# A change to a kernel

A Trainium2 kernel in Tile for eight cores. Each change is traced through the code before it is run; then its result is given, and at the end why.

## The inputs

From the reference program:

~~~python
kernel_name = 'mk_xattn_seq_d1_seqx_r2_03d48e'
~~~

The reference program's inputs, by name, type and shape, before any split over the cores:

~~~text
x: bfloat16 [4, 1024, 1024]
ctx_2048: bfloat16 [4, 1601, 1024]
mask_Bx1xSxS2_ff0: bfloat16 [4, 1, 1024, 1601]
L0_xattn_Wq: bfloat16 [1024, 1024]
L0_xattn_bq: bfloat16 [1024]
L0_xattn_Wk: bfloat16 [1024, 256]
L0_xattn_bk: bfloat16 [256]
L0_xattn_Wv: bfloat16 [1024, 256]
L0_xattn_bv: bfloat16 [256]
L0_xattn_Wo: bfloat16 [1024, 1024]
L0_xattn_bo: bfloat16 [1024]
L0_xattn_gamma: bfloat16 [1024]
L0_xattn_beta: bfloat16 [1024]
~~~

## The kernel

This version passes the check below.

~~~python
from contextlib import ExitStack
from concourse import bass, mybir
from concourse.libnrt import PhysicalAddress, logical_to_physical_core_id
from concourse.kernels.custom_comms.mesh import tile_mesh_allgather_device
from concourse.masks import make_identity
from concourse.replica_groups import get_dma_mask_from_physical
F32 = mybir.dt.float32
BF16 = mybir.dt.bfloat16
AF = mybir.ActivationFunctionType
ALU = mybir.AluOpType
P = 128
S = 1601
NS = 13
H = 1024
LB = 4
EPS = 1e-6
NARMS = 128
PB = 22
PB2 = 17
SCALE = 32 ** -0.5
RZ_LO, RZ_HI = 1e-30, 1e20
MASK_OFF, MASK_LO, MASK_HI = -300.0, -60.0, 20.0
def input_shard_spec():
    return {
        "x": (("core_a", "core_b"), "hbm", None),
        "ctx_2048": (("core_a", "core_b"), None, None),
        "mask_Bx1xSxS2_ff0": (("core_a", "core_b"), None, "hbm", None),
    }
def rows(s):
    return min(P, S - s * P)
def kernel(tc, ins, outs):
    nc = tc.nc
    x = ins["x"][0]
    ctx = ins["ctx_2048"][0]
    mask = ins["mask_Bx1xSxS2_ff0"][0, 0]
    wq, wk, wv, wo = (ins["L0_xattn_W" + c] for c in "qkvo")
    bq, bk, bv, bo = (ins["L0_xattn_b" + c] for c in "qkvo")
    gamma, beta = ins["L0_xattn_gamma"], ins["L0_xattn_beta"]
    out = outs[0]
    outer = ExitStack()
    es = ExitStack()
    with outer:
        const = outer.enter_context(tc.sbuf_pool(name="const", bufs=1))
        late = outer.enter_context(ExitStack())
        ec = es.enter_context
        outer.push(es)
        two = ec(tc.sbuf_pool(name="two", bufs=2))
        four = ec(tc.sbuf_pool(name="four", bufs=4))
        pp = ec(tc.sbuf_pool(name="pp", bufs=PB))
        ps_s = ec(tc.psum_pool(name="ps_s", bufs=3))
        ps_m = ec(tc.psum_pool(name="ps_m", bufs=1))
        x_sb = const.tile([P, LB, H], BF16, name="x_sb")
        wqp = const.tile([P, 2, 8, 4, P], BF16, name="wqp")
        wk_sb = const.tile([P, 8, 256], BF16, name="wk_sb")
        wv_sb = const.tile([P, 8, 256], BF16, name="wv_sb")
        brow = const.tile([10, P], BF16, name="brow")
        bvb = const.tile([P, 256], BF16, name="bvb")
        ctxT = const.tile([P, 8, NS * P], BF16, name="ctxT")
        KT = const.tile([P, 2, NS * P], BF16, name="KT")
        V = const.tile([P, NS + 1, 8, 34], BF16, name="V")
        vlast = const.tile([16, 2, 16, 34], BF16, name="vlast")
        klast = const.tile([P, 2, 64], BF16, name="klast")
        kpat = const.tile([P, 68], BF16, name="kpat")
        biasc = const.tile([P, 10], F32, name="biasc")
        mhalf = const.tile([P, 1], F32, name="mhalf")
        epst = const.tile([P, 1], F32, name="epst")
        rzall = const.tile([P, LB, 32], F32, name="rzall")
        mok = const.tile([P, 2, LB, 2], F32, name="mok")
        mcnt = const.tile([P, 3, LB, 2], F32, name="mcnt")
        ones = const.tile([P, 1], BF16, name="ones")
        okm = const.tile([P, 2 * LB * 32 + 4 * LB], F32, name="okm")
        flags = const.tile([1, 8, 16], F32, name="flags")
        ident = const.tile([P, P], BF16, name="ident")
        blocks = [(i * P, P) for i in range(LB)]
        NB = len(blocks)
        recv = [nc.dram_tensor(f"recv{i}", [8, n, H], BF16) for i, (_, n) in enumerate(blocks)]
        cc = ec(tc.collective(replica_groups=[list(range(8))], shared_outs=[r[:] for r in recv] + [flags[:]], sems=NB + 7))
        ec(tc.manual_schedule())
        early = ExitStack()
        outer.push(early)
        pp2 = early.enter_context(tc.sbuf_pool(name="pp2", bufs=PB2, side="right"))
        ps2 = ExitStack()
        outer.push(ps2)
        ps_x = [ps2.enter_context(tc.psum_pool(name="ps_x", bufs=1))]
        x_r = x.rearrange("(b p) h -> p b h", p=P)
        wq_r = wq[:, :].rearrange("(k p) n -> p k n", p=P)
        wk_r = wk[:, :].rearrange("(k p) n -> p k n", p=P)
        wv_r = wv[:, :].rearrange("(k p) n -> p k n", p=P)
        wo_r = wo[:, :].rearrange("(k p) n -> p k n", p=P)
        ld = nc.sync.dma_start
        ctx_nat = {}
        mask_nat = {}
        wq_st = {}
        def load_ctx(s):
            t = pp2.tile([P, H], BF16, name="q")
            ctx_nat[s] = t
            n = rows(s)
            ld(out=t[:n, :], in_=ctx[s * P : s * P + n, :])
        def load_mask(lb):
            t = two.tile([P, S], BF16, name="maskn")
            mask_nat[lb] = t
            ld(out=t[:], in_=mask[lb * P : (lb + 1) * P, :])
        def load_x(lb):
            ld(out=x_sb[:, lb, :], in_=x_r[:, lb, :])
        def load_wq(c, i):
            t = pp2.tile([P, H], BF16, name="q")
            wq_st[c, i] = t
            ld(out=t[:].rearrange("p (k n) -> p k n", k=2), in_=wq_r[:, 2 * i : 2 * i + 2, c * 512 : c * 512 + 512])
        def perm_wq(c, k, op):
            op(wqp[:, c, k].rearrange("p g (j d) -> p g j d", j=4), wq_st[c, k // 2][:, (k % 2) * 512 : (k % 2) * 512 + 512].rearrange("p (j g d) -> p g j d", j=4, g=4))
        ld(out=brow[0:4, :].rearrange("g (j d) -> g j d", j=4), in_=bq[0:512].rearrange("(j g d) -> g j d", j=4, g=4))
        ld(out=brow[4:8, :].rearrange("g (j d) -> g j d", j=4), in_=bq[512:1024].rearrange("(j g d) -> g j d", j=4, g=4))
        ld(out=brow[8:10, :], in_=bk[:].rearrange("(c n) -> c n", c=2))
        load_ctx(0)
        ld(out=wk_sb[:], in_=wk_r)
        load_x(0)
        for i in range(4):
            load_wq(0, i)
        load_ctx(1)
        load_mask(0)
        load_ctx(2)
        load_ctx(3)
        load_ctx(4)
        ld(out=bvb[:], in_=bv[None, :].to_broadcast([P, 256]))
        ld(out=wv_sb[:], in_=wv_r)
        for s in range(5, 9):
            load_ctx(s)
        load_x(1)
        for i in range(4):
            load_wq(1, i)
        warm = pp.tile([P, 2, 512], BF16, name="p")[:, 0, :]
        nc.vector.memset(warm, 0.0)
        make_identity(nc, ident[:])
        nc.vector.memset(V[:, :, :, 32:33], 1.0)
        nc.vector.memset(mhalf[:], -0.5)
        nc.vector.memset(ones[:], 1.0)
        nc.vector.memset(epst[:], EPS)
        nc.gpsimd.memset(kpat[:], 0.0)
        for j in range(4):
            nc.gpsimd.memset(kpat[32 * j : 32 * j + 32, :].rearrange("p (g w) -> p g w", w=17)[:, :, 4 * j : 4 * j + 1], 1.0)
        for c in range(2):
            nc.gpsimd.tensor_copy(vlast[:, c, :, 32:33], ident[:16, :16, None])
        xT = {}
        QT = {}
        emT = {}
        onat = {}
        flip = [0]
        now = [-1]
        def misc(shape, dt):
            flip[0] ^= 1
            pool = ps_x[0] if ps_x and flip[0] else ps_m
            return pool.tile(shape, dt, name="m")
        def chunks(n, cost, fn):
            return [(cost, lambda i=i: fn(i)) for i in range(n)]
        def warmup(n):
            t = ps_s.tile([P, 2, 512], F32, name="s")
            for i in range(n):
                nc.tensor.matmul(t[:, i % 2, :], warm[:, 0:P], warm, start=True, stop=True)
        def bias_item():
            t = misc([P, 10], BF16)
            nc.tensor.transpose(t[:], brow[:], ident[:10, :10])
            nc.vector.tensor_copy(biasc[:], t[:])
        def xt_item(lb, op=nc.vector.tensor_copy):
            def f(i):
                t = misc([P, 8, P], BF16)
                for k in range(8):
                    nc.tensor.transpose(t[:, k, :], x_sb[:, lb, k * P : (k + 1) * P], ident[:])
                xT[lb] = four.tile([P, 8, P], BF16, name="xT")
                op(xT[lb][:], t[:])
            return chunks(1, 1024, f)
        def ct_item(s, op=nc.vector.tensor_copy):
            def f(i):
                n = rows(s)
                t = misc([P, 8, P], BF16)
                src = ctx_nat.pop(s)
                for k in range(8):
                    nc.tensor.transpose(t[:, k, :n], src[:n, k * P : (k + 1) * P], ident[:n, :n])
                op(ctxT[:, :, s * P : s * P + n], t[:, :, :n])
            return chunks(1, 1024, f)
        def q_item(lb, c):
            st = {}
            def f(i):
                if i == 0:
                    st["t"] = misc([P, 4, P], F32)
                t = st["t"]
                for k in (2 * i, 2 * i + 1):
                    for g in range(4):
                        nc.tensor.matmul(t[:, g, :], wqp[:, c, k, g, :], xT[lb][:, k, :], start=(g == 0 and k == 0), stop=(g == 3 and k == 7))
                if i == 3:
                    q = two.tile([P, 4, P], BF16, name="QT", bufs=3)
                    QT[lb, c] = q
                    nc.vector.tensor_tensor(q[:], t[:], biasc[:, 4 * c : 4 * c + 4, None].to_broadcast([P, 4, P]), ALU.add)
            return chunks(4, 1024, f)
        def qg_item(lb, c, g):
            def f(i):
                t = misc([P, P], F32)
                for k in range(8):
                    nc.tensor.matmul(t[:], wqp[:, c, k, g, :], xT[lb][:, k, :], start=k == 0, stop=k == 7)
                if g == 0:
                    QT[lb, c] = two.tile([P, 4, P], BF16, name="QT", bufs=3)
                nc.vector.tensor_scalar(QT[lb, c][:, g, :], t[:], biasc[:, 4 * c + g : 4 * c + g + 1], None, ALU.add)
            return chunks(1, 1024, f)
        def k_item(ss, c):
            st = {}
            def f(i):
                if i == 0:
                    st["t"] = misc([P, 4, P], F32)
                t = st["t"]
                s = ss[i]
                n = rows(s)
                for k in range(8):
                    nc.tensor.matmul(t[:, i, :n], wk_sb[:, k, c * P : (c + 1) * P], ctxT[:, k, s * P : s * P + n], start=(i == 0 and k == 0), stop=(i == len(ss) - 1 and k == 7))
                if i == len(ss) - 1:
                    w = sum(rows(a) for a in ss)
                    nc.vector.tensor_scalar(KT[:, c, ss[0] * P : ss[0] * P + w], t[:].rearrange("p a b -> p (a b)")[:, 0:w], biasc[:, 8 + c : 9 + c], None, ALU.add)
                    if ss[-1] == NS - 1:
                        nc.vector.tensor_tensor(klast[:, c, :], kpat[:, 0:64], KT[:, c, S - 1 : S].to_broadcast([P, 64]), ALU.mult)
            return chunks(len(ss), 1024, f)
        v_done = {}
        def v_item(ss, c):
            st = {}
            def f(i):
                if i == 0:
                    st["t"] = misc([P, 4, P], F32)
                t = st["t"]
                s = ss[i]
                n = rows(s)
                for k in range(8):
                    nc.tensor.matmul(t[:n, i, :], ctxT[:, k, s * P : s * P + n], wv_sb[:, k, c * P : (c + 1) * P], start=(i == 0 and k == 0), stop=(i == len(ss) - 1 and k == 7))
                if i == len(ss) - 1:
                    m = len(ss)
                    nc.vector.tensor_tensor(
                        V[:n, ss[0] : ss[0] + m, 4 * c : 4 * c + 4, 0:32],
                        t[:n, 0:m, :].rearrange("p a (h d) -> p a h d", h=4),
                        bvb[:n, None, c * P : (c + 1) * P].to_broadcast([n, m, P]).rearrange("p a (h d) -> p a h d", h=4),
                        ALU.add,
                    )
                    v_done.update({(x, c): now[0] for x in ss if x != NS - 1})
            return chunks(len(ss), 1024, f)
        def vtail_item(c):
            def f(i):
                t = misc([P, 2, P], F32)
                c0 = c * P
                for k in range(8):
                    nc.tensor.matmul(t[64:128, 0, 0:64], ctxT[:, k, S - 65 : S - 1], wv_sb[:, k, c0 + 64 : c0 + 128], start=k == 0, stop=k == 7)
                for k in range(8):
                    nc.tensor.matmul(t[:16, 1, :], ctxT[:, k, S - 1 : S].to_broadcast([P, 16]), wv_sb[:, k, c0 : c0 + P], start=k == 0, stop=k == 7)
                nc.vector.tensor_tensor(
                    V[64:128, NS, 4 * c + 2 : 4 * c + 4, 0:32],
                    t[64:128, 0, 0:64].rearrange("p (h d) -> p h d", h=2),
                    bvb[64:128, c0 + 64 : c0 + 128].rearrange("p (h d) -> p h d", h=2),
                    ALU.add,
                )
                row = two.tile([16, P], BF16, name="vrow", bufs=1)
                nc.vector.tensor_tensor(row[:], t[:16, 1, :], bvb[:16, c0 : c0 + P], ALU.add)
                nc.vector.tensor_tensor(
                    vlast[:, c, :, 0:32].rearrange("p (j g) d -> p j g d", g=4),
                    row[:].rearrange("p (j d) -> p j d", j=4)[:, :, None, :].to_broadcast([16, 4, 4, 32]),
                    ident[:16, :16].rearrange("p (j g) -> p j g", g=4)[:, :, :, None].to_broadcast([16, 4, 4, 32]),
                    ALU.mult,
                )
                v_done[NS - 1, c] = now[0]
            return chunks(1, 1536, f)
        def m_item(lb, half):
            def f(i):
                if half == 0:
                    emT[lb] = four.tile([P, NS + 1, P], BF16, name="emT")
                t = misc([P, 8, P], BF16)
                mk = mask_nat[lb]
                for i in range(8 if half == 0 else 4):
                    s0 = (8 * half + i) * P
                    nc.tensor.transpose(t[:, i, :], mk[:, s0 : s0 + P], ident[:])
                if half == 1:
                    nc.tensor.transpose(t[0:64, 4, :], mk[:, S - 65 : S - 1], ident[:])
                    nc.tensor.transpose(t[64:128, 4, :], mk[:, S - 65 : S - 1], ident[:])
                    nc.tensor.transpose(t[:, 5, :], mk[:, S - 1 : S].to_broadcast([P, P]), ident[:])
                n = 8 if half == 0 else 6
                nc.scalar.activation(emT[lb][:, 8 * half : 8 * half + n, :], t[:, 0:n, :], AF.Exp)
            return chunks(1, 1024 if half == 0 else 896, f)
        def mask_range(lb, i):
            hf, kind = divmod(i, 3)
            m = mask_nat[lb][:, hf * 801 : min(S, hf * 801 + 801)]
            d = two.tile([P, 801], BF16, name="mscr", bufs=1)[:, 0 : min(801, S - hf * 801)]
            acc = mcnt[:, kind, lb, hf : hf + 1]
            if kind == 0:
                nc.vector.tensor_scalar(d, m, MASK_LO, 0.0, ALU.is_lt, ALU.add, accum_out=acc)
            elif kind == 1:
                nc.vector.tensor_scalar(d, m, MASK_OFF, 0.0, ALU.is_le, ALU.add, accum_out=acc)
            else:
                nc.vector.tensor_scalar(d, m, MASK_HI, 0.0, ALU.is_gt, ALU.add, accum_out=acc)
        def mask_ok():
            nc.vector.tensor_tensor(mok[:, 0], mcnt[:, 0], mcnt[:, 1], ALU.is_equal)
            nc.vector.tensor_scalar(mok[:, 1], mcnt[:, 2], 0.0, None, ALU.is_equal)
        phases = [(lb, c) for c in range(2) for lb in range(LB)]
        steps = [(ph, s) for ph in range(8) for s in range(NS)]
        NT = len(steps)
        first = [ph * NS for ph in range(8)]
        s_ps = {}
        p_sb = {}
        def scores(t):
            ph, s = steps[t]
            lb, c = phases[ph]
            n = rows(s)
            tl = [ps_s.tile([P, 2, 512], F32, name="s") for _ in range(2)]
            if s == NS - 1:
                for j in range(4):
                    r = slice(32 * j, 32 * j + 32)
                    o = slice(64 * (j // 2), 64 * (j // 2) + 64)
                    nc.tensor.matmul(tl[0][o, j % 2, :], KT[r, c, S - 65 : S - 1], QT[lb, c][r].rearrange("p g l -> p (g l)"), start=True, stop=True)
                for g in range(4):
                    nc.tensor.matmul(tl[1][:16, 0, 0:P], klast[:, c, 16 * g : 16 * g + 16], QT[lb, c][:, g, :], start=g == 0, stop=g == 3)
                s_ps[t] = tl
                return
            for j in range(4):
                r = slice(32 * j, 32 * j + 32)
                nc.tensor.matmul(tl[j // 2][:n, j % 2, :], KT[r, c, s * P : s * P + n], QT[lb, c][r].rearrange("p g l -> p (g l)"), start=True, stop=True)
            s_ps[t] = tl
        def expo(t, h):
            ph, s = steps[t]
            n = rows(s)
            pool = pp2 if (t < NS and h == 1) else pp
            p = pool.tile([P, 8, P], BF16, name="q" if pool is pp2 else "p")
            p_sb[t, h] = p
            if s == NS - 1:
                if h == 0:
                    nc.scalar.activation(p[:].rearrange("p a l -> p (a l)"), s_ps[t][0][:].rearrange("p a l -> p (a l)"), AF.Exp, scale=SCALE)
                else:
                    nc.scalar.activation(p[:16, 0, :], s_ps[t][1][:16, 0, 0:P], AF.Exp, scale=SCALE)
                return
            nc.scalar.activation(p[:n].rearrange("p a l -> p (a l)"), s_ps[t][h][:n].rearrange("p a l -> p (a l)"), AF.Exp, scale=SCALE)
        def on_pool(t, h):
            return h == 1 and t < NT - 6 and steps[t][1] != NS - 1 and (t < 13 or t % 2 == 1)
        def mult(t, h):
            ph, s = steps[t]
            lb = phases[ph][0]
            n = rows(s)
            p = p_sb[t, h]
            eng = nc.gpsimd if on_pool(t, h) else nc.vector
            if s == NS - 1:
                if h == 0:
                    eng.tensor_tensor(p[:], p[:], emT[lb][:, s, None, :].to_broadcast([P, 8, P]), ALU.mult)
                else:
                    eng.tensor_tensor(p[:16, 0, :], p[:16, 0, :], emT[lb][:16, NS, :], ALU.mult)
                return
            eng.tensor_tensor(p[:n], p[:n], emT[lb][:n, s, None, :].to_broadcast([n, 8, P]), ALU.mult)
        av_ps = {}
        av_done = {}
        def av_chunk(ph, h, t):
            lb, c = phases[ph]
            s = steps[t][1]
            n = rows(s)
            if s == 0:
                pool = ps_m if (ph, h) == (7, 1) else av_pool[0]
                av_ps[ph, h] = pool.tile([P, 8, 33], F32, name="m")
            a = av_ps[ph, h]
            if s == NS - 1:
                p = p_sb[t, 0]
                q = p_sb[t, 1]
                if h == 1:
                    p_sb.pop((t, 0))
                    p_sb.pop((t, 1))
                o = slice(64 * h, 64 * h + 64)
                for i in range(8):
                    nc.tensor.matmul(a[:, i, :], p[o, i, :], V[o, s + h, 4 * c + 2 * h + i // 4, 0:33], start=False, stop=False)
                nc.tensor.matmul(a[:], q[:16, 0, :], vlast[:, c, 8 * h : 8 * h + 8, 0:33], start=False, stop=True)
            else:
                p = p_sb.pop((t, h))
                for i in range(8):
                    nc.tensor.matmul(a[:, i, :], p[:n, i, :], V[:n, s, 4 * c + 2 * h + i // 4, 0:33], start=(s == 0 and i == 0), stop=False)
            if s == NS - 1:
                if lb not in onat:
                    onat[lb] = four.tile([P, 32, 32], BF16, name="onat")
                h0 = 16 * c + 8 * h
                rz = rzall[:, lb, h0 : h0 + 8, None]
                nc.vector.reciprocal(rz, a[:, :, 32:33])
                nc.vector.tensor_tensor(onat[lb][:, h0 : h0 + 8, :], a[:, :, 0:32], rz.to_broadcast([P, 8, 32]), ALU.mult)
                av_done[ph, h] = now[0]
        oT = {}
        yt = {}
        stt = {}
        L = {}
        def open_late():
            early.close()
            L["one"] = lp = late.enter_context(tc.sbuf_pool(name="late", bufs=1, side="right"))
            L["two"] = late.enter_context(tc.sbuf_pool(name="late2", bufs=2, side="right"))
            for nm, shape in (("wo", [P, 8, H]), ("bo", [P, H]), ("ga", [P, H]), ("be", [P, H])):
                L[nm] = lp.tile(shape, BF16, name="l_" + nm)
            ld(out=L["wo"][:], in_=wo_r)
            for nm, src in (("bo", bo), ("ga", gamma), ("be", beta)):
                ld(out=L[nm][:], in_=src[None, :].to_broadcast([P, H]))
        def ot_part(lb, k0, k1, t, op):
            if lb not in oT:
                oT[lb] = L["two"].tile([P, 8, P], BF16, name="oT", bufs=3)
            o = onat[lb][:].rearrange("p h d -> p (h d)")
            for k in range(k0, k1):
                nc.tensor.transpose(t[:, k - k0, :], o[:, k * P : (k + 1) * P], ident[:])
            op(oT[lb][:, k0:k1, :], t[:, 0 : k1 - k0, :])
        def ot_item(lb, k0, k1):
            return chunks(1, 128 * (k1 - k0), lambda i: ot_part(lb, k0, k1, misc([P, 8, P], BF16), nc.vector.tensor_copy))
        def xb_pre(lb):
            yt[lb] = two.tile([P, H], F32, name="yt", bufs=1)
            nc.gpsimd.tensor_tensor(yt[lb][:], x_sb[:, lb, :], L["bo"][:], ALU.add)
        def op_item(lb, hf):
            st = {}
            cs = slice(hf * 512, hf * 512 + 512)
            def f(i):
                if i == 0:
                    st["t"] = misc([P, 512], F32)
                t = st["t"]
                for k in (2 * i, 2 * i + 1):
                    nc.tensor.matmul(t[:], oT[lb][:, k, :], L["wo"][:, k, cs], start=k == 0, stop=k == 7)
                if i == 3:
                    if hf == 0:
                        stt[lb] = two.tile([P, 2, 6], F32, name="stt")
                    nc.vector.tensor_tensor(yt[lb][:, cs], t[:], yt[lb][:, cs], ALU.add)
                    nc.vector.bn_stats(stt[lb][:, hf, :], yt[lb][:, cs])
                    if hf == 1:
                        finish(lb)
            return chunks(4, 1024, f)
        yc = {}
        def pre_item(hf):
            lb = LB - 1
            st = {}
            cs = slice(hf * 512, hf * 512 + 512)
            def f(i):
                if i == 0:
                    st["t"] = misc([P, 512], F32)
                t = st["t"]
                if i == 0:
                    nc.tensor.matmul(t[:], ident[:], x_sb[:, lb, cs], start=True, stop=False)
                    nc.tensor.matmul(t[:], ident[:], L["bo"][:, cs], start=False, stop=False)
                else:
                    for k in (2 * i - 2, 2 * i - 1):
                        nc.tensor.matmul(t[:], oT[lb][:, k, :], L["wo"][:, k, cs], start=False, stop=k == 3)
                if i == 2:
                    if hf == 0:
                        yc["hi"] = L["one"].tile([P, H], BF16, name="ychi")
                        yc["lo"] = L["one"].tile([P, H], BF16, name="yclo")
                    nc.vector.tensor_copy(yc["hi"][:, cs], t[:])
                    nc.vector.tensor_tensor(yc["lo"][:, cs], t[:], yc["hi"][:, cs], ALU.subtract)
            return chunks(3, 1024, f)
        def yc_add(o, hf):
            cs = slice(hf * 512, hf * 512 + 512)
            nc.tensor.matmul(o, ident[:], yc["hi"][:, cs], start=True, stop=False)
            nc.tensor.matmul(o, ident[:], yc["lo"][:, cs], start=False, stop=False)
        def moments(lb):
            mv = two.tile([P, 2], F32, name="mv")
            nc.vector.bn_aggr(mv[:], stt[lb][:].rearrange("p a b -> p (a b)"))
            ve = two.tile([P, 1], F32, name="ve")
            nc.vector.tensor_scalar(ve[:], mv[:, 1:2], EPS, None, ALU.add)
            rs = two.tile([P, 1], F32, name="rs")
            nc.gpsimd.tensor_tensor(rs[:], ve[:], mhalf[:], ALU.pow)
            return mv, rs
        dveq = []
        def finish(lb):
            y = yt[lb]
            ob = L["two"].tile([P, H], BF16, name="ob")
            st = {}
            def mom():
                st["m"] = moments(lb)
            def center(cs):
                nc.vector.scalar_tensor_tensor(y[:, cs], y[:, cs], st["m"][0][:, 0:1], L["ga"][:, cs], ALU.subtract, ALU.mult)
            def shift(cs):
                nc.vector.scalar_tensor_tensor(ob[:, cs], y[:, cs], st["m"][1][:, 0:1], L["be"][:, cs], ALU.mult, ALU.add)
            dveq.append(mom)
            for f in (center, shift):
                for cs in (slice(0, 512), slice(512, 1024)):
                    dveq.append(lambda f=f, cs=cs: f(cs))
            dveq.append(lambda: gather(lb, ob))
        def gather(blk, ob):
            r0, n = blocks[blk]
            last = blk == NB - 1
            for arm in tc.SwitchCoreId([mybir.EngineType.Pool, mybir.EngineType.SP], n=NARMS):
                rank = arm.logical % 8
                first_id = arm.logical - rank
                phys = [logical_to_physical_core_id(first_id + r, arm.node_id_4, trn_type="TRN2") for r in range(8)]
                masks = [get_dma_mask_from_physical(phys[r], phys[0]) for r in range(8)]
                if rank == 0:
                    nc.sync.dma_start(out=out[0, r0 : r0 + n, :], in_=ob[:n])
                    if blk == 0:
                        cc.wait_entry_barrier(synchronizes=[recv[blk][:]])
                    if not last:
                        total = sum(bin(m).count("1") for m in masks[1:])
                        cc.wait_inc(cc.sems[blk], total, acquire=[recv[blk][:]])
                    for r in range(1, 8):
                        if last:
                            cc.wait_inc(cc.sems[blk + r - 1], bin(masks[r]).count("1"), acquire=[recv[blk][r]])
                        b = (r % 2) * 512 + r0
                        nc.sync.dma_start(out=out[r // 2, b : b + n, :], in_=recv[blk][r])
                else:
                    to = PhysicalAddress.from_phys(phys[0])
                    sem = cc.sems[blk + rank - 1 if last else blk]
                    cc.remote_dma(recv[blk][rank], ob[:n], remote_sem=sem, pid=to.pnc, routing_id=to.rid, dma_engine_mask=masks[rank])
        def true_max_path():
            with ExitStack() as fs:
                fe = fs.enter_context
                sb = fe(tc.sbuf_pool(name="f_sb", bufs=2))
                psa = fe(tc.psum_pool(name="f_psa", bufs=4))
                psb = fe(tc.psum_pool(name="f_psb", bufs=2))
                fe(tc.manual_schedule())
                mine = nc.dram_tensor("f_mine", [LB * P, H], BF16)
                every = nc.dram_tensor("f_every", [8 * LB * P, H], BF16)
                for lb in range(LB):
                    mk = sb.tile([P, S], BF16, name="mk")
                    nc.sync.dma_start(out=mk[:], in_=mask[lb * P : (lb + 1) * P, :])
                    t = psa.tile([P, 8, P], BF16, name="pa")
                    for k in range(8):
                        nc.tensor.transpose(t[:, k, :], x_sb[:, lb, k * P : (k + 1) * P], ident[:])
                    xt = sb.tile([P, 8, P], BF16, name="xt")
                    nc.vector.tensor_copy(xt[:], t[:])
                    on = sb.tile([P, 32, 32], BF16, name="on")
                    for c in range(2):
                        t = psa.tile([P, 4, P], F32, name="pa")
                        for g in range(4):
                            for k in range(8):
                                nc.tensor.matmul(t[:, g, :], wqp[:, c, k, g, :], xt[:, k, :], start=(g == 0 and k == 0), stop=(g == 3 and k == 7))
                        q = sb.tile([P, 4, P], BF16, name="q")
                        nc.vector.tensor_tensor(q[:], t[:], biasc[:, 4 * c : 4 * c + 4, None].to_broadcast([P, 4, P]), ALU.add)
                        for j in range(4):
                            for g in range(4):
                                r = slice(32 * j, 32 * j + 32)
                                sc = sb.tile([P, S], F32, name="sc")
                                for s0 in range(0, S, 512):
                                    n = min(512, S - s0)
                                    t = psa.tile([P, 512], F32, name="pa")
                                    nc.tensor.matmul(t[:, :n], q[r, g, :], KT[r, c, s0 : s0 + n], start=True, stop=True)
                                    nc.vector.scalar_tensor_tensor(sc[:, s0 : s0 + n], t[:, :n], SCALE, mk[:, s0 : s0 + n], ALU.mult, ALU.add)
                                top = sb.tile([P, 1], F32, name="top")
                                nc.vector.tensor_reduce(top[:], sc[:], mybir.AxisListType.X, ALU.max, negate=True)
                                pr = sb.tile([P, S], BF16, name="pr")
                                nc.scalar.activation(pr[:], sc[:], AF.Exp, bias=top[:])
                                pT = sb.tile([P, NS, P], BF16, name="pT")
                                for ss in (range(0, 8), range(8, NS)):
                                    t = psa.tile([P, 8, P], BF16, name="pa")
                                    for i, s in enumerate(ss):
                                        n = rows(s)
                                        nc.tensor.transpose(t[:n, i, :], pr[:, s * P : s * P + n], ident[:])
                                        nc.vector.tensor_copy(pT[:n, s, :], t[:n, i, :])
                                a = psb.tile([P, 33], F32, name="pb")
                                for s in range(NS):
                                    n = rows(s)
                                    nc.tensor.matmul(a[:], pT[:n, s, :], V[:n, s, 4 * c + j, 0:33], start=s == 0, stop=s == NS - 1)
                                rz = sb.tile([P, 1], F32, name="rz")
                                nc.vector.reciprocal(rz[:], a[:, 32:33])
                                nc.vector.tensor_scalar(on[:, 16 * c + 4 * j + g, :], a[:, 0:32], rz[:], None, ALU.mult)
                    t = psa.tile([P, 8, P], BF16, name="pa")
                    for k in range(8):
                        nc.tensor.transpose(t[:, k, :], on[:].rearrange("p h d -> p (h d)")[:, k * P : (k + 1) * P], ident[:])
                    ot = sb.tile([P, 8, P], BF16, name="ot")
                    nc.vector.tensor_copy(ot[:], t[:])
                    y = sb.tile([P, H], F32, name="y")
                    st = sb.tile([P, 2, 6], F32, name="st")
                    nc.vector.tensor_tensor(y[:], x_sb[:, lb, :], L["bo"][:], ALU.add)
                    for hf in range(2):
                        cs = slice(hf * 512, hf * 512 + 512)
                        t = psa.tile([P, 512], F32, name="pa")
                        for k in range(8):
                            nc.tensor.matmul(t[:], ot[:, k, :], L["wo"][:, k, cs], start=k == 0, stop=k == 7)
                        nc.vector.tensor_tensor(y[:, cs], t[:], y[:, cs], ALU.add)
                        nc.vector.bn_stats(st[:, hf, :], y[:, cs])
                    mv = sb.tile([P, 2], F32, name="mv")
                    nc.vector.bn_aggr(mv[:], st[:].rearrange("p a b -> p (a b)"))
                    rs = sb.tile([P, 1], F32, name="rs")
                    nc.vector.tensor_scalar(rs[:], mv[:, 1:2], EPS, None, ALU.add)
                    nc.gpsimd.tensor_tensor(rs[:], rs[:], mhalf[:], ALU.pow)
                    nc.vector.scalar_tensor_tensor(y[:], y[:], mv[:, 0:1], L["ga"][:], ALU.subtract, ALU.mult)
                    ob = sb.tile([P, H], BF16, name="ob")
                    nc.vector.scalar_tensor_tensor(ob[:], y[:], rs[:, 0:1], L["be"][:], ALU.mult, ALU.add)
                    nc.sync.dma_start(out=mine[lb * P : (lb + 1) * P, :], in_=ob[:])
                tile_mesh_allgather_device(tc, every[:], mine[:], replica_groups=[list(range(8))])
                nc.sync.dma_start(out=out[:, :, :].rearrange("b l h -> (b l) h"), in_=every[:])
        NZ = LB * 32
        fl = {}
        def check_z(c0, c1):
            z = rzall[:].rearrange("p a h -> p (a h)")[:, c0:c1]
            nc.gpsimd.tensor_scalar(okm[:, c0:c1], z, RZ_LO, None, ALU.is_ge)
            nc.gpsimd.tensor_scalar(okm[:, NZ + c0 : NZ + c1], z, RZ_HI, None, ALU.is_le)
        def check_early():
            check_z(0, NZ - 16)
            nc.gpsimd.tensor_copy(okm[:, 2 * NZ :], mok[:].rearrange("p a b c -> p (a b c)"))
        def check_last():
            check_z(NZ - 16, NZ)
            okr = okm[:, 0 : 2 * NZ].rearrange("p (a z) -> p a z", a=2)
            ok = const.tile([P, 2], F32, name="oke")
            fl["ok"] = ok
            nc.vector.tensor_reduce(ok[:, 0:1], okr[:, :, 0 : NZ - 16], mybir.AxisListType.XY, ALU.min)
            nc.vector.tensor_reduce(ok[:, 1:2], okm[:, 2 * NZ :], mybir.AxisListType.X, ALU.min)
            okr = okm[:, 0 : 2 * NZ].rearrange("p (a z) -> p a z", a=2)
            okl = const.tile([P, 1], F32, name="okl")
            nc.vector.tensor_reduce(okl[:], okr[:, :, NZ - 16 : NZ], mybir.AxisListType.XY, ALU.min)
            nc.vector.tensor_tensor(okl[:], okl[:], fl["ok"][:, 0:1], ALU.mult)
            okb = const.tile([P, 1], BF16, name="okb")
            nc.vector.tensor_tensor(okb[:], okl[:], fl["ok"][:, 1:2], ALU.mult)
            fl["okb"] = okb
        def send_flag():
            t = ps_m.tile([1, 1], F32, name="m")
            nc.tensor.matmul(t[:], fl["okb"][:], ones[:], start=True, stop=True)
            mine = const.tile([1, 16], F32, name="mine")
            nc.vector.tensor_copy(mine[:], t[:].to_broadcast([1, 16]))
            cc.remote_dma_broadcast_einops(flags[:], mine[:], remote_sem=cc.sems[NB + 6], repeat="R p f -> S p R f")
        def recv_flag():
            cc.wait_inc(cc.sems[NB + 6], 16, acquire=[flags[:]])
            low = const.tile([1, 1], F32, name="low")
            nc.vector.tensor_reduce(low[:], flags[:, :, 0], mybir.AxisListType.X, ALU.min)
            bad = const.tile([1, 1], mybir.dt.int32, name="bad")
            nc.vector.tensor_scalar(bad[:], low[:], float(P), None, ALU.is_lt)
            return bad
        def run(item):
            for _, f in item:
                f()
        warmup(10)
        bias_item()
        run(ct_item(0))
        run(k_item([0], 0))
        run(xt_item(0))
        for k in range(8):
            perm_wq(0, k, nc.vector.tensor_copy if k % 2 == 0 else nc.scalar.copy)
        run(q_item(0, 0))
        scores(0)
        work = []
        def add(e, d, item, ready=None):
            work.append([e, d, item, ready])
        for t in range(11):
            add(t, t + 1 if t < 4 else t, k_item([t + 2], 0))
            if t + 3 < NS:
                add(t, t + 1 if t < 4 else t, ct_item(t + 3))
            if t == 4:
                add(t, t + 1, xt_item(1))
            if t in (5, 6, 8, 9):
                add(t, t + 1, qg_item(1, 0, (5, 6, 8, 9).index(t)))
        add(11, 12, m_item(1, 0))
        add(11, 13, m_item(1, 1))
        for ss in ((0, 1), (2, 3), (4, 5), (6, 7), (8, 9), (10, 11), (12,)):
            add(11, 99, v_item(ss, 0))
        add(11, 99, vtail_item(0))
        add(16, 23, xt_item(2))
        add(17, 24, q_item(2, 0))
        add(22, 25, m_item(2, 0))
        add(22, 26, m_item(2, 1))
        quads = [(0, 1, 2, 3), (4, 5, 6, 7), (8, 9, 10, 11), (12,)]
        add(26, 40, k_item(quads[0], 1))
        add(27, 36, xt_item(3))
        add(27, 37, q_item(3, 0))
        add(27, 40, k_item(quads[1], 1))
        add(34, 38, m_item(3, 0))
        add(34, 39, m_item(3, 1))
        add(28, 45, k_item(quads[2], 1))
        add(28, 48, k_item(quads[3], 1))
        add(36, 50, q_item(0, 1))
        for q4 in quads:
            add(36, 62, v_item(q4, 1))
        add(36, 62, vtail_item(1))
        add(54, 63, q_item(1, 1))
        def done(ph):
            return lambda: av_done.get((ph, 1), 999) < now[0]
        add(60, 76, q_item(2, 1))
        add(65, 999, ot_item(0, 0, 8), done(4))
        add(65, 999, op_item(0, 0), done(4))
        add(65, 999, op_item(0, 1), done(4))
        add(73, 89, q_item(3, 1))
        add(74, 999, ot_item(3, 0, 4))
        add(74, 999, pre_item(0))
        add(74, 999, pre_item(1))
        add(78, 999, ot_item(1, 0, 8), done(5))
        add(78, 999, op_item(1, 0), done(5))
        add(78, 999, op_item(1, 1), done(5))
        add(91, 999, ot_item(2, 0, 8), done(6))
        add(91, 999, op_item(2, 0), lambda: done(6)() and not dveq)
        add(91, 999, op_item(2, 1), done(6))
        av = [(ph, h, ph * NS + s) for ph in range(8) for h in range(2) for s in range(NS) if (ph, h) != (7, 1)]
        av7 = [(7, 1, 7 * NS + s) for s in range(NS)]
        side = {}
        def at(t, f, *a):
            side.setdefault(t, []).append((f, a))
        for s in range(9, NS):
            at(s - 8, load_ctx, s)
        for i in range(6):
            at(12 + i, mask_range, 0, i)
        at(4, load_mask, 1)
        for i in range(8):
            at(14 + i, perm_wq, 1, i, nc.vector.tensor_copy)
        at(12, load_x, 2)
        at(12, load_x, 3)
        for i in range(6):
            at(21 + i, mask_range, 1, i)
        at(18, load_mask, 2)
        for i in range(6):
            at(31 + i, mask_range, 2, i)
        at(28, load_mask, 3)
        for i in range(6):
            at(44 + i, mask_range, 3, i)
        at(51, mask_ok)
        at(NT - 4, check_early)
        for t, lb in ((63, 0), (76, 1), (90, 2)):
            at(t, xb_pre, lb)
        av_pool = []
        AV_START = 12
        def v_ok(a, t):
            return v_done.get((steps[a[2]][1], phases[a[0]][1]), 999) < t
        def av_ready(a, t):
            ph, h, ta = a
            lag = 4 if on_pool(ta, h) else 3 - (h == 0 and steps[ta][1] != NS - 1)
            if t >= NT - 6:
                lag = 2
            return t >= AV_START and ta + lag <= t and v_ok(a, t) and (ta != first[ph] or (ph, h) == (7, 1) or max(av_done.values(), default=-1) < t)
        def run_av(t, n):
            used = 0
            while av and n > 0 and av_ready(av[0], t):
                if not av_pool:
                    ps2.close()
                    ps_x.clear()
                    av_pool.append(ec(tc.psum_pool(name="ps_a", bufs=1)))
                av_chunk(*av.pop(0))
                used += 264
                n -= 1
            while av7 and n > 0 and not work and av_ready(av7[0], t):
                av_chunk(*av7.pop(0))
                used += 264
                n -= 1
            return used
        def step_work(t, budget):
            now[0] = t
            for f, a in side.get(t, ()):
                f(*a)
            ended = 0
            for _ in range(2 if t >= first[7] else 1):
                if dveq:
                    dveq.pop(0)()
            backlog = len(p_sb)
            eager = t >= first[6] and (not work or not av or av[0][0] < 7)
            left = budget - run_av(t, 7 if eager else 2 if backlog < 18 or t >= first[7] else 3 if backlog < 26 else 4)
            while work:
                e, d, item, ready = work[0]
                late_ = any(w[1] <= t for w in work)
                if not late_ and (e > t or left < 512 or (ready and not ready()) or ended >= (3 if ps_x else 1)):
                    break
                c, f = item.pop(0)
                f()
                left -= c
                if not item:
                    work.pop(0)
                    ended += 1
            if left > 264:
                run_av(t, int(left // 264))
        def p_room(t, h):
            cap = PB - 1
            while sum(1 for k in p_sb if not (k[0] < NS and k[1] == 1)) >= cap and not (t < NS and h == 1):
                if av and v_ok(av[0], 998):
                    if not av_pool:
                        run_av(t, 1)
                    else:
                        av_chunk(*av.pop(0))
                else:
                    run(work.pop(0)[2])
        now[0] = 0
        for f, a in side.pop(0, ()):
            f(*a)
        expo(0, 0)
        run(ct_item(1))
        expo(0, 1)
        run(m_item(0, 0))
        run(k_item([1], 0))
        scores(1)
        run(m_item(0, 1))
        run(ct_item(2))
        mult(0, 0)
        for t in range(1, NT):
            if t == 40:
                open_late()
            p_room(t, 0)
            expo(t, 0)
            mult(t - 1, 1)
            step_work(t, 2200)
            if t + 1 < NT:
                scores(t + 1)
            p_room(t, 1)
            expo(t, 1)
            mult(t, 0)
        mult(NT - 1, 1)
        lb = LB - 1
        while work or dveq:
            while dveq:
                dveq.pop(0)()
            if work:
                run(work.pop(0)[2])
        sq = two.tile([P, 1], F32, name="sq")
        nc.scalar.activation(sq[:], epst[:], AF.Sqrt)
        both = ps_s.tile([P, 2, 512], F32, name="s")
        yp = [both[:, 0, :]]
        spare = both[:, 1, :]
        yc_add(yp[0], 0)
        def dummy(n):
            for _ in range(n):
                nc.tensor.matmul(spare, ident[:], x_sb[:, 0, 0:512], start=True, stop=True)
        dummy(2)
        while len(av) > 1:
            av_chunk(*av.pop(0))
        dummy(2)
        while av:
            av_chunk(*av.pop(0))
        yp.append(ps_s.tile([P, 2, 512], F32, name="s")[:, 0, :])
        yc_add(yp[1], 1)
        while len(av7) > 1:
            av_chunk(*av7.pop(0))
        stt[lb] = two.tile([P, 2, 6], F32, name="stt")
        fresh = ps_s.tile([P, 2, 8, P], BF16, name="s")
        for k0 in (4, 6):
            ot_part(lb, k0, k0 + 2, fresh[:, (k0 - 4) // 2], nc.scalar.copy)
            if av7:
                av_chunk(*av7.pop(0))
            for hf in range(2):
                for k in (k0, k0 + 1):
                    nc.tensor.matmul(yp[hf], oT[lb][:, k, :], L["wo"][:, k, hf * 512 : hf * 512 + 512], start=False, stop=k == 7)
                if k0 == 6:
                    nc.vector.bn_stats(stt[lb][:, hf, :], yp[hf])
        mv = two.tile([P, 2], F32, name="mv")
        nc.vector.bn_aggr(mv[:], stt[lb][:].rearrange("p a b -> p (a b)"))
        sd = two.tile([P, 1], F32, name="sd")
        nc.scalar.activation(sd[:], mv[:, 1:2], AF.Sqrt, bias=epst[:])
        rs = two.tile([P, 1], F32, name="rs")
        nc.vector.reciprocal(rs[:], sd[:])
        nm = two.tile([P, 1], F32, name="nm")
        nc.vector.scalar_tensor_tensor(nm[:], mv[:, 0:1], -1.0, rs[:], ALU.mult, ALU.mult)
        ob = L["two"].tile([P, H], BF16, name="ob")
        nn = L["two"].tile([P, H], BF16, name="oT", bufs=3)
        y = two.tile([P, H], F32, name="yt", bufs=1)
        A, B, C = slice(0, 512), slice(512, 768), slice(768, 1024)
        nc.scalar.activation(nn[:, C], yp[1][:, 256:512], AF.Identity, scale=rs[:, 0:1], bias=nm[:, 0:1])
        nc.scalar.activation(nn[:, B], yp[1][:, 0:256], AF.Identity, scale=rs[:, 0:1], bias=nm[:, 0:1])
        nc.gpsimd.tensor_tensor(nn[:, C], nn[:, C], L["ga"][:, C], ALU.mult)
        nc.gpsimd.tensor_tensor(ob[:, C], nn[:, C], L["be"][:, C], ALU.add)
        nc.vector.scalar_tensor_tensor(y[:, A], yp[0], mv[:, 0:1], L["ga"][:, A], ALU.subtract, ALU.mult)
        nc.vector.scalar_tensor_tensor(ob[:, A], y[:, A], rs[:, 0:1], L["be"][:, A], ALU.mult, ALU.add)
        nc.vector.tensor_tensor(nn[:, B], nn[:, B], L["ga"][:, B], ALU.mult)
        nc.vector.tensor_tensor(ob[:, B], nn[:, B], L["be"][:, B], ALU.add)
        check_last()
        gather(NB - 1, ob)
        send_flag()
        bad = recv_flag()
        es.close()
        unsafe = nc.values_load(bad[0:1, 0:1], min_val=0, max_val=1, skip_runtime_bounds_check_because="the comparison yields 0 or 1")
        with tc.If(unsafe != 0, preferred_fallthrough_block=False):
            true_max_path()
~~~

## The check

Each version is built for the chip and then run in the instruction-level simulator with its race detector on. The run must end, and the outputs must be finite and agree with the reference within bounds. A version can fail by a data race, a semaphore race, a deadlock, NaN or inf, wrong values, a read of memory that it has not written, or a refusal by the build. The simulator fills memory that was never written with NaN and refuses most reads of bytes that still belong to an earlier tile. Tile gives a tile its slot at its first write; tiles of one tag take their slots in the order in which the code first writes them, while other ready work may be reordered; a deadlock over slots is found when the kernel is built.

## Change 1, to the kernel above

~~~diff
--- before.py
+++ after.py
@@ -702,7 +702,7 @@
             lag = 4 if on_pool(ta, h) else 3 - (h == 0 and steps[ta][1] != NS - 1)
             if t >= NT - 6:
                 lag = 2
-            return t >= AV_START and ta + lag <= t and v_ok(a, t) and (ta != first[ph] or (ph, h) == (7, 1) or max(av_done.values(), default=-1) < t)
+            return t >= AV_START and ta + lag <= t and v_ok(a, t) and (ta != first[ph] or (ph, h) == (7, 1) or max(av_done.values(), default=-1) < t - 1)
         def run_av(t, n):
             used = 0
             while av and n > 0 and av_ready(av[0], t):
~~~

### Trace

1. The diff has one hunk. In `av_ready`, the test on the first chunk of an attention group goes from `max(av_done.values(), default=-1) < t` to `< t - 1`. It directly touches no tile, shape or semaphore. It moves the step at which the trace emits a new group's chunk 0 (tag "m" in `ps_a`, bufs=1), and with it everything gated by `done(ph)`.

2. Does the condition ever block for good? `av_done` holds the step of the last finished group, so the test turns true two steps later instead of one. `default=-1` gives -1 < t-1 for t>=12. The tail's `while len(av) > 1` ignores readiness. Nothing blocks in the trace itself.

3. Can the p slots run out? `p_room` counts live tiles against `PB - 1` = 21 and forces `av_chunk` without `av_ready`. Early in the kernel the forced chunk is the oldest one, long since multiplied. `open_late` at t=40 closes the pool of the `pp2` tiles of phase 0. The c=0 V items, entered at e=11, finish near t=20, and group (0,1) drains at up to 4 chunks a step. One extra step per group leaves it well before 40. This closes.

4. The fixed-time entries in `side` do not move with the groups. Among them is `for t, lb in ((63, 0), (76, 1), (90, 2)): at(t, xb_pre, lb)`. `xb_pre` writes `yt[lb] = two.tile([P, H], F32, name="yt", bufs=1)` on gpsimd. There is one slot, so `yt[1]` waits until the last reader of `yt[0]`. Those readers are the `center` and `shift` entries of `finish(0)`, emitted through `dveq`, one per step before t=91. Are they emitted in time?

5. Passing version, phase 4 (t=52..64). The (4,0) chunk at t=64 has s=12, so its lag is 3 and it runs at 67. `av_done[4,0]=67` lets (4,1) start at 68. The work head is then `ot_item(0,0,8)`, gated by `done(4)`, so leftover budget goes to chunks. Backlog is between 18 and 25, so 3 chunks cost 792, and `int(1408 // 264)` = 5 more follow, 8 in all. The other 5 run at 69, so `av_done[4,1]=69` and `done(4)` holds at 70.

6. The output work follows. At 70, `ot_item` ends, and `ended >= 1` stops the step. Backlog is about 11, so 2 chunks cost 528 and leave 1672, which admits two 1024 chunks a step. `op_item(0,0)` takes 71 and 72, and `op_item(0,1)` takes 73 and 74. `finish(0)` queues at 74, after that step's `dveq` pop. `mom` is emitted at 75, the centers at 76 and 77, the shifts at 78 and 79. Thus `nc.gpsimd.tensor_tensor(rs[:], ve[:], mhalf[:], ALU.pow)` stands on gpsimd at 75, ahead of `xb_pre(1)` at 76. The shifts on vector already have their `rs`, so they finish, `yt[0]` is freed and `xb_pre(1)` proceeds. The margin is one step.

7. Changed version. (4,0) still ends at 67, since its last chunk is bound by lag and the step's spare budget lets it catch up. At 68 the test is 67 < 67, false. At 69 it is true: 8 chunks run, and 5 more at 70. `done(4)` holds at 71, where `ot_item` runs. The op items take 72 to 75, backlog staying below 18, and `finish(0)` queues at 75. `mom` is popped at 76.

8. What comes first within step 76? `step_work` runs `for f, a in side.get(t, ()): f(*a)` before `dveq.pop(0)()`. So `xb_pre(1)` is emitted on gpsimd ahead of the lb=0 `pow`. `yt[1]` needs the slot of `yt[0]`. That is freed after the shifts, which read `st["m"][1]`, the `rs` written by that `pow`. The `pow` sits behind `xb_pre(1)` on gpsimd, whose queue the Trainium skill describes as strict FIFO. This closes a cycle: xb_pre(1), slot, shift(0), pow(0), xb_pre(1).

9. Could the scheduler lift `pow` over `xb_pre(1)`? `ec(tc.manual_schedule())` encloses this code, which points to emission in the written order; its body is not printed. The (90, 2) entry is a later place of the same kind and has more slack: `mom` for lb=1 need only precede step 90. It is not met first.

10. PSUM bufs, V and mask tiles keep their order, and no arithmetic or operand changed. Here, races or wrong values do not arise from the later emission alone. The forecast is a deadlock over the `yt` slot, found when the kernel is built; the only doubt is reordering under `manual_schedule`.

Verdict before the run: it deadlocks (chance of passing: 12 in 100).

### Result

The version deadlocked.

~~~text
concourse.bass_interp.DeadlockException: Deadlock detected!
Tile yt_3468 (needed by I-3469, InstTensorTensor from kernel.py::402) is waiting for a slot of tag 'yt' (without tag= or offset=, a tile's tag is its name) of pool 'two' (bufs=1); all of that tag's slots are held by yt_3063.
Tile m_3913 (needed by I-3914, InstMatmult from kernel.py::430) is waiting for a slot of tag 'm' (without tag= or offset=, a tile's tag is its name) of pool 'ps_m' (bufs=1); all of that tag's slots are held by m_3593.
If the tiles on a line above must be live at the same time, raise bufs= for their tag or give some of them another tag.
Core 0, ins I-3475, InstTensorTensor from kernel.py::452 deadlocked waiting for instruction I-3469, InstTensorTensor from kernel.py::402 to start in instruction I-3475
Core 0, ins I-3592, InstTensorScalarPtr from kernel.py::464 deadlocked waiting for instruction I-3475, InstTensorTensor from kernel.py::452 to complete in instruction I-3592
Core 0, ins I-3606, InstTensorTensor from kernel.py::345 deadlocked waiting for instruction I-3592, InstTensorScalarPtr from kernel.py::464 to start in instruction I-3606
Core 0, ins I-3609, InstTensorTensor from kernel.py::345 deadlocked waiting for instruction I-3475, InstTensorTensor from kernel.py::452 to start in instruction I-3609
Core 0, ins I-3610, InstTensorScalarPtr from kernel.py::464 deadlocked waiting for instruction I-3475, InstTensorTensor from kernel.py::452 to complete in instruction I-3610
Core 0, ins I-3610, InstTensorScalarPtr from kernel.py::464 deadlocked waiting for instruction I-3606, InstTensorTensor from kernel.py::345 to start in instruction I-3610
Core 0, ins I-3620, InstReciprocal from kernel.py::375 deadlocked waiting for instruction I-3610, InstTensorScalarPtr from kernel.py::464 to start in instruction I-3620
Core 0, ins I-3621, InstTensorTensor from kernel.py::376 deadlocked waiting for instruction I-3620, InstReciprocal from kernel.py::375 to complete in instruction I-3621
[cut]
~~~

## Trying a fix

Step 8 found it: I-3469 is `xb_pre(1)`, needing the slot of `yt_3063`; I-3475 is lb 0's `pow` behind it, and I-3592 the waiting shift. Recounted, `mom` for lb 1 reaches step 90 too, so both preloads must follow the shifts, whatever their step. The message is cut.

~~~diff
--- before.py
+++ after.py
@@ -467,4 +467,6 @@
                 for cs in (slice(0, 512), slice(512, 1024)):
                     dveq.append(lambda f=f, cs=cs: f(cs))
+            if lb + 1 < LB - 1:
+                dveq.append(lambda: xb_pre(lb + 1))
             dveq.append(lambda: gather(lb, ob))
         def gather(blk, ob):
@@ -663,5 +665,5 @@
         add(74, 999, pre_item(1))
         add(78, 999, ot_item(1, 0, 8), done(5))
-        add(78, 999, op_item(1, 0), done(5))
+        add(78, 999, op_item(1, 0), lambda: done(5)() and not dveq)
         add(78, 999, op_item(1, 1), done(5))
         add(91, 999, ot_item(2, 0, 8), done(6))
@@ -692,6 +694,5 @@
         at(51, mask_ok)
         at(NT - 4, check_early)
-        for t, lb in ((63, 0), (76, 1), (90, 2)):
-            at(t, xb_pre, lb)
+        at(63, xb_pre, 0)
         av_pool = []
         AV_START = 12
~~~

Each later `xb_pre` now follows the `pow` and both shifts of the block before, so the Pool queue cannot close the cycle. `xb_pre(1)` should come at step 81 and `xb_pre(2)` near 93, ahead of their output items near 85 and 97. The new risk is an output item that reads `yt` before its entry is made; the `not dveq` tests cover it. No tile is added, and the delayed groups still fit the p slots through `p_room`. Chance of passing: 89 in 100.

The patched version passed the check.

The run confirms that the written order was the fault; the patched version was not run on a chip. The patch cures it and keeps the delay. "both preloads must follow the shifts" is false: they must follow the `pow`, and in the passing version `xb_pre(1)` came before the shifts. "the `not dveq` tests cover it" leaves out that `late_` and `p_room` skip such tests; here they do not reach these two, since from `op_item(1, 0)` on every deadline is 999 and `p_room` then finds a chunk to force. No run tested that hunk or step 90 alone.

## Why change 1 failed

The rule comes from the message: where the written order is kept, as under `manual_schedule` here, a one-slot tile must not be requested ahead of an instruction, on the same engine, that its holder's last reader needs. Before the change, block 0's `mom` was emitted one step ahead of the fixed entry for `xb_pre(1)`. Only that one step protected the order; nothing in the code tied the two together.

On a chip. The build stops while the instructions are being ordered, so no program exists and nothing reaches a chip.

The trace in hindsight. The forecast was right, for the real cause. Step 8 decided it, with the one-step margin from steps 5 to 7.

Step 7 is false in "8 chunks run, and 5 more at 70". On the trace's own premise that (4,0) ends at 67, 13 + 1 + 6 + 1 = 21 tiles are live at `p_room(68, 1)`, so it forces one chunk; `p_room(69, 0)` forces another. Eight run in step 69's `step_work` and three at 70, so `av_done[4,1]` is 70 all the same.

Step 3's "finish near t=20" was an estimate. Its "at up to 4 chunks a step" is the limit of the first `run_av` call only; left-over budget and `p_room` can add chunks, as step 5 counts. Step 6's 528 for two chunks holds at step 70 only. Two more chunks run there from the left-over budget, so from 71 to 74 one chunk a step is ready, and two work chunks still fit. Step 9's doubt about reordering under `manual_schedule` is settled: I-3475 waits for I-3469. Its "has more slack" does not survive a recount under the change: `av_done[5,1]` is 83, `ot_item(1, 0, 8)` runs at 84, and the output items fill 85 to 89. Block 1's `mom` is then popped at 90, after that step's side entry. The patched version has no fixed entry at 76 or 90.

To carry over. When a change delays work that is placed by readiness, recount it against every entry fixed to a step number, the later ones too. For a `bufs=1` tag, check that the next tile's first write is not queued, on an engine whose written order is kept (as under `manual_schedule`), ahead of an instruction that the old tile's last reader needs.
